# A change to a kernel

A Trainium2 kernel in raw Bass. Each change is traced through the code before it is run; then its result is given, and at the end why.

## The inputs

From the reference program:

~~~python
kernel_name = 'mk_conv_seq_d2_conv_nchw16_4f304d'
~~~

The reference program's inputs, by name, type and shape:

~~~text
x: float32 [8, 16, 512, 512]
L0_conv_alpha_param: float32 []
L0_conv_beta_param: float32 []
L1_conv_alpha_param: float32 []
L1_conv_beta_param: float32 []
~~~

## The kernel

This version passes the check below.

~~~python
from contextlib import ExitStack
import concourse.bass as bass
from concourse import mybir
ALU = mybir.AluOpType
ACT = mybir.ActivationFunctionType
F32 = mybir.dt.float32
F32R = mybir.dt.float32r
I32 = mybir.dt.int32
AX = mybir.AxisListType
P = 128
IMAGES = 8
STRIDE = 124
CLASSES = 4
TAIL_ROWS = P // IMAGES
UNIT = 3
PAD = 2
STEPS = 10
LAYERS = 2
DT = 0.01
EPS = 1e-6
LN2 = 0.6931471805599453
SAFE_MAX = 9.7
SMOOTH = {-1: 1, 0: 2, 1: 1}
SLOPE = {-1: -1, 1: 1}
SMOOTH2 = {-2: 1, -1: 4, 0: 6, 1: 4, 2: 1}
SMOOTH_SLOPE = {-2: -1, -1: -2, 1: 2, 2: 1}
SLOPE2 = {-2: 1, 0: -2, 2: 1}
FIELDS = {
    "b": (SLOPE, SMOOTH, 1 / 8),
    "r": (SLOPE2, SMOOTH2, 1 / 64),
    "a": (SMOOTH, SLOPE, 1 / 8),
    "q": (SMOOTH_SLOPE, SMOOTH_SLOPE, 1 / 64),
    "p": (SMOOTH2, SLOPE2, 1 / 64),
}
BANDS = [(f, w) for f, (_, cols, _) in FIELDS.items() for w in sorted(set(cols.values()))]
def curvature_flow(nc, x, alphas, betas, out):
    n_images, rows, cols = x.shape
    groups = n_images // IMAGES
    slots = CLASSES * IMAGES + 1
    tail = slots - 1
    units = slots // UNIT
    layer_units = units * STEPS
    width = cols + 2 * PAD
    tail_row = STRIDE * CLASSES
    assert slots % UNIT == 0 and units % 2 == 1 and layer_units % 2 == 0
    assert tail_row + TAIL_ROWS == rows and n_images % IMAGES == 0
    saved = nc.dram_tensor("layer_input", (P, slots, cols), F32).ap()
    with ExitStack() as ctx:
        def sb(name, shape, dt=F32):
            return ctx.enter_context(nc.sbuf_tensor(name, shape, dt))
        def sem(name):
            return ctx.enter_context(nc.semaphore(name))
        U = sb("state", [P, slots, width])
        HI = [sb(f"state_hi{i}", [P, UNIT, width], F32R) for i in range(2)]
        LO = [sb(f"state_lo{i}", [P, UNIT, width], F32R) for i in range(2)]
        W = sb("bands", [P, 2, len(BANDS), P], F32R)
        base = sb("bases", [P, 2, len(FIELDS), P])
        kinds = ["bs", "bb", "rs", "aa", "qq", "g", "rk"]
        work = sb("work", [P, 2 * len(kinds) * UNIT, cols])
        buf = {k: [work[:, (2 * i + h) * UNIT:(2 * i + h + 1) * UNIT, :] for h in range(2)]
               for i, k in enumerate(kinds)}
        BS, BB, RS, AA, QQ, G, RK = (buf[k] for k in kinds)
        stage = work[:, 0:slots, :]
        params = sb("params", [P, 4])
        factor = sb("factors", [P, LAYERS, 6])
        cur = sb("factors_of_layer", [P, 6])
        peak = sb("peaks", [P, CLASSES + 1])
        peak_all = sb("peaks_of_all_rows", [P, CLASSES + 1])
        peak1 = sb("peak", [P, 1])
        clip_flag = sb("clip_flag", [P, 1], I32)
        def bank(name):
            return ctx.enter_context(nc.psum_tensor(name, [P, cols], F32))
        PB, PR = [bank("ps_b")] * 2, [bank("ps_r")] * 2
        PA, PQ, PP = ([bank(f"ps_{f}{i}") for i in range(2)] for f in "aqp")
        PS = {"b": PB, "r": PR, "a": PA, "q": PQ, "p": PP}
        zeroed = sem("zeroed")
        based = sem("based")
        banded = sem("banded")
        params_in = sem("params_in")
        setup = sem("setup")
        loading = sem("loading")
        loaded = sem("loaded")
        peaked = sem("peaked")
        peak_reduced = sem("peak_reduced")
        flag_made = sem("flag_made")
        factors_set = sem("factors_set")
        staging = sem("staging")
        staged = sem("staged")
        scaled = sem("scaled")
        blended = sem("blended")
        storing = sem("storing")
        state_saved = sem("state_saved")
        hi_made = sem("hi_made")
        split_made = sem("split_made")
        ready = {f: sem(f"{f}_ready") for f in FIELDS}
        clipped = sem("clipped")
        b_read, r_read = sem("b_read"), sem("r_read")
        a_squared, q_squared = sem("a_squared"), sem("q_squared")
        a_read, q_read, p_read = sem("a_read"), sem("q_read"), sem("p_read")
        g_made = sem("g_made")
        t1_made, t2_made = sem("t1_made"), sem("t2_made")
        k_numer = sem("k_numer")
        d_squared, k_logged, k_recip = sem("d_squared"), sem("k_logged"), sem("k_recip")
        h_logged, h_powered, h_logged2, h_recip = (sem(n) for n in ("h_logged", "h_powered", "h_logged2", "h_recip"))
        h_sum1, h_numer = sem("h_sum1"), sem("h_numer")
        k_scaled, k_clipped = sem("k_scaled"), sem("k_clipped")
        h_scaled, h_clipped = sem("h_scaled"), sem("h_clipped")
        d_summed, d_clipped = sem("d_summed"), sem("d_clipped")
        added, updated = sem("added"), sem("updated")
        moving = sem("moving")
        exchanged = sem("exchanged")
        SPLIT0 = 4
        BANK1, BANK2 = 1, 2
        BUF = 2
        EXCH = units - 3
        block = ctx.enter_context(nc.Block())
        @block.sync
        def _(sp):
            for n, v in enumerate([*alphas, *betas]):
                sp.dma_start(params[:, n:n + 1], v.partition_broadcast(P)).then_inc(params_in, 16)
            sp.sem_inc(exchanged, EXCH)
            sp.sem_inc(state_saved, 1)
            sp.wait_ge(zeroed, 2)
            def exchange(m, s0):
                n = 0
                def move(dst, src):
                    nonlocal n
                    sp.dma_start(dst, src).then_inc(moving, 16)
                    n += 1
                if m < 3:
                    k = min(UNIT, IMAGES - UNIT * m)
                    move(U[0:1, s0:s0 + k, :], U[1:2, s0:s0 + k, :])
                if m == 2:
                    move(U[126:128, 0:1, :], U[2:4, IMAGES:IMAGES + 1, :])
                if m >= 3:
                    k = min(UNIT, tail - UNIT * m)
                    up = s0 - IMAGES
                    move(U[126:128, bass.ds(up, k), :], U[2:4, bass.ds(s0, k), :])
                    down = s0 - 1
                    move(U[0:2, bass.ds(down, UNIT), :], U[124:126, bass.ds(down - IMAGES, UNIT), :])
                if m == units - 1:
                    for i in range(IMAGES):
                        t0, s = TAIL_ROWS * i, tail - IMAGES + i
                        move(U[t0:t0 + 2, tail, :], U[124:126, s, :])
                        move(U[126:128, s, :], U[t0 + 2:t0 + 4, tail, :])
                    move(U[TAIL_ROWS - 1:P:TAIL_ROWS, tail, :], U[TAIL_ROWS - 2:P:TAIL_ROWS, tail, :])
                sp.wait_ge(moving, 16 * n)
                sp.sem_clear(moving)
                sp.sem_inc(exchanged, 1)
            def all_steps(layer_no):
                with sp.Fori(0, STEPS) as step:
                    first = layer_no * layer_units + step * units
                    for m in range(3):
                        sp.wait_ge(updated, first + (m + 1 + BUF))
                        exchange(m, UNIT * m)
                    with sp.Fori(3, units - 1) as m:
                        sp.wait_ge(updated, first + m + (1 + BUF))
                        exchange(3, m * UNIT)
                    sp.wait_ge(updated, first + (units + BUF))
                    exchange(units - 1, UNIT * (units - 1))
            with sp.Fori(0, groups) as g:
                im0 = g * IMAGES
                def image_rows(dst, src, own):
                    pairs = []
                    for c in range(CLASSES):
                        lo, hi = (0 if c == 0 else 2, P - 2) if own else (0, P)
                        pairs.append((dst[lo:hi, c * IMAGES:(c + 1) * IMAGES, :],
                                      src[bass.ds(im0, IMAGES), c * STRIDE + lo:c * STRIDE + hi, :].rearrange("i r c -> r i c")))
                    lo = 2 if own else 0
                    for i in range(IMAGES):
                        pairs.append((dst[TAIL_ROWS * i + lo:TAIL_ROWS * (i + 1), tail, :],
                                      src[im0 + i, tail_row + lo:rows, :]))
                    return pairs
                data = U[:, :, PAD:PAD + cols]
                pairs = image_rows(data, x, False)
                for a, b in pairs:
                    sp.dma_start(a, b).then_inc(loading, 16)
                sp.wait_ge(loading, 16 * len(pairs))
                sp.sem_clear(loading)
                sp.sem_inc(loaded, 1)
                for layer in range(LAYERS):
                    all_steps(g * LAYERS + layer)
                    pairs = image_rows(stage, x, False) if layer == 0 else [(stage, saved)]
                    for a, b in pairs:
                        sp.dma_start(a, b).then_inc(staging, 16)
                    sp.wait_ge(staging, 16 * len(pairs))
                    sp.sem_clear(staging)
                    sp.sem_inc(staged, 1)
                    sp.wait_ge(blended, (g * LAYERS + layer) * (CLASSES + 1) + (CLASSES + 2))
                    pairs = [(saved, data)] if layer == 0 else [(b, a) for a, b in image_rows(data, out, True)]
                    for a, b in pairs:
                        sp.dma_start(a, b).then_inc(storing, 16)
                    sp.wait_ge(storing, 16 * len(pairs))
                    sp.sem_clear(storing)
                    sp.sem_inc(state_saved, 1)
        @block.gpsimd
        def _(pool):
            pool.memset(U[:, :, 0:PAD], 0.0).then_inc(zeroed, 1)
            pool.memset(U[:, :, PAD + cols:width], 0.0).then_inc(zeroed, 1)
            pool.wait_ge(zeroed, 2)
            pool.sem_inc(k_numer, BUF)
            pool.sem_inc(updated, BUF)
            count = 0
            def chain(ins):
                nonlocal count
                ins.then_inc(based, 1)
                count += 1
                pool.wait_ge(based, count)
            for f, (taps, _, scale) in enumerate(FIELDS.values()):
                m = base[:, 0, f, :]
                chain(pool.memset(m, 0.0))
                for d, tap in taps.items():
                    chain(pool.affine_select(out=m, in_=m, compare_op=ALU.not_equal, fill=tap * scale, base=-d,
                                             pattern=[[-1, P]], channel_multiplier=1))
                blocks = base[:, 1, f, :].rearrange("p (b c) -> p b c", b=IMAGES)
                chain(pool.affine_select(out=blocks, in_=m.rearrange("p (b c) -> p b c", b=IMAGES),
                                         compare_op=ALU.is_ge, fill=0.0, base=0,
                                         pattern=[[-TAIL_ROWS, IMAGES], [0, TAIL_ROWS]], channel_multiplier=1))
                chain(pool.affine_select(out=blocks, in_=blocks,
                                         compare_op=ALU.is_ge, fill=0.0, base=TAIL_ROWS - 1,
                                         pattern=[[TAIL_ROWS, IMAGES], [0, TAIL_ROWS]], channel_multiplier=-1))
            def slots_of(k):
                return (k % units) * UNIT
            def split(n, h):
                s = slots_of(n)
                u = U[:, bass.ds(s, UNIT), :]
                pool.wait_ge(exchanged, n + 1)
                pool.wait_ge(ready["p"], n * UNIT + (SPLIT0 - UNIT))
                pool.tensor_copy(HI[h][:], u).then_inc(hi_made, 1)
                pool.wait_ge(hi_made, n + 1)
                pool.tensor_tensor(LO[h][:], u, HI[h][:].bitcast(F32), ALU.subtract).then_inc(split_made, 1)
            def k_numerator(n, h):
                pool.wait_ge(p_read, n * UNIT + (UNIT + BANK2))
                pool.tensor_tensor(RS[h], RS[h], QQ[h], ALU.subtract).then_inc(k_numer, 1)
            def update(n, h):
                s = slots_of(n)
                inner = U[:, bass.ds(s, UNIT), PAD + 1:PAD + cols - 1]
                pool.wait_ge(d_clipped, n + 1)
                pool.tensor_tensor(inner, inner, RK[h][:, :, 1:cols - 1], ALU.add).then_inc(added, 1)
                pool.wait_ge(added, n + 1)
                pool.tensor_copy(U[:, bass.ds(s, UNIT), PAD:PAD + cols:cols - 1],
                                 U[:, bass.ds(s, UNIT), PAD + 1:PAD + cols - 1:cols - 3]).then_inc(updated, 1)
            with pool.Fori(0, groups) as g:
                pool.wait_ge(loaded, g + 1)
                pool.wait_ge(peaked, (g + 1) * (CLASSES + 1))
                pool.partition_all_reduce(peak_all[:], peak[:], P, bass.bass_isa.ReduceOp.max).then_inc(peak_reduced, 1)
                with pool.Fori(0, LAYERS) as layer:
                    n0 = (g * LAYERS + layer) * layer_units
                    pool.wait_ge(blended, (g * LAYERS + layer) * (CLASSES + 1) + 1)
                    split(n0, 0)
                    split(n0 + 1, 1)
                    k_numerator(n0, 0)
                    split(n0 + 2, 0)
                    pool.wait_ge(state_saved, g * LAYERS + layer + 1)
                    with pool.Fori(n0 + 2, n0 + (layer_units - 2), 2) as k:
                        for h in range(2):
                            k_numerator(k + (h - 1), 1 - h)
                            update(k + (h - 2), h)
                            split(k + (h + 1), 1 - h)
                    k = n0 + layer_units
                    k_numerator(k - 3, 1)
                    update(k - 4, 0)
                    split(k - 1, 1)
                    k_numerator(k - 2, 0)
                    update(k - 3, 1)
                    k_numerator(k - 1, 1)
                    update(k - 2, 0)
                    update(k - 1, 1)
        @block.tensor
        def _(pe):
            pe.wait_ge(banded, 2)
            pe.sem_inc(ready["p"], SPLIT0)
            bank_free = {"b": b_read, "r": r_read, "a": a_read, "q": q_read, "p": p_read}
            def unit(n, h, last):
                pe.wait_ge(split_made, n + 1)
                for j in range(UNIT):
                    kind = 1 if last and j == UNIT - 1 else 0
                    t = n * UNIT + j
                    half = (h + j) % 2
                    for f, (_, taps, _) in FIELDS.items():
                        pe.wait_ge(bank_free[f], t + 1)
                        ps = PS[f][half]
                        parts = [(d, w, part[h]) for d, w in taps.items() for part in (HI, LO)]
                        for i, (d, w, part) in enumerate(parts):
                            mm = pe.matmul(ps[:], W[:, kind, BANDS.index((f, w)), :],
                                           part[:, j, PAD + d:PAD + d + cols],
                                           start=(i == 0), stop=(i == len(parts) - 1))
                        mm.then_inc(ready[f], 1)
            with pe.Fori(0, groups * LAYERS * layer_units, 2 * units) as n0:
                with pe.Fori(n0, n0 + (units - 1), 2) as n:
                    unit(n, 0, False)
                    unit(n + 1, 1, False)
                unit(n0 + (units - 1), 0, True)
                with pe.Fori(n0 + units, n0 + (2 * units - 1), 2) as n:
                    unit(n, 1, False)
                    unit(n + 1, 0, False)
                unit(n0 + (2 * units - 1), 1, True)
        @block.scalar
        def _(act):
            act.preload_act_table_set("natural_log_exp_and_others")
            act.sem_inc(b_read, BANK1)
            act.sem_inc(r_read, BANK1)
            def squares(n, h, j, clip):
                t = n * UNIT + j
                half = (h + j) % 2
                if clip:
                    act.wait_ge(clipped, t + 1)
                else:
                    act.wait_ge(ready["b"], t + 1)
                if j == 0:
                    act.wait_ge(h_scaled, n + 1)
                act.activation(BS[h][:, j, :], PS["b"][half][:], ACT.Copy)
                act.activation(BB[h][:, j, :], PS["b"][half][:], ACT.Square).then_inc(b_read, 1)
                if not clip:
                    act.wait_ge(ready["r"], t + 1)
                if j == 0:
                    act.wait_ge(d_summed, n + 1)
                act.activation(RS[h][:, j, :], PS["r"][half][:], ACT.Copy).then_inc(r_read, 1)
                if not clip:
                    act.wait_ge(ready["a"], t + 1)
                act.activation(AA[h][:, j, :], PS["a"][half][:], ACT.Square).then_inc(a_squared, 1)
                if not clip:
                    act.wait_ge(ready["q"], t + 1)
                if j == 0:
                    act.wait_ge(k_numer, n + 1)
                act.activation(QQ[h][:, j, :], PS["q"][half][:], ACT.Square).then_inc(q_squared, 1)
            def k_chain(n, h, i):
                if i == 0:
                    act.wait_ge(g_made, n * UNIT + UNIT)
                    act.wait_ge(updated, n + 1)
                    act.activation(RK[h], G[h], ACT.Square, bias=1.0).then_inc(d_squared, 1)
                if i == 1:
                    act.wait_ge(d_squared, n + 1)
                    act.activation(RK[h], RK[h], ACT.Ln, bias=EPS).then_inc(k_logged, 1)
                if i == 2:
                    act.wait_ge(k_logged, n + 1)
                    act.activation(RK[h], RK[h], ACT.Exp, scale=-1.0).then_inc(k_recip, 1)
            def h_chain(n, h, i):
                if i == 0:
                    act.wait_ge(d_squared, n + 1)
                    act.activation(G[h], G[h], ACT.Ln, bias=1.0 + EPS).then_inc(h_logged, 1)
                if i == 1:
                    act.wait_ge(h_logged, n + 1)
                    act.activation(G[h], G[h], ACT.Exp, scale=1.5, bias=LN2).then_inc(h_powered, 1)
                if i == 2:
                    act.wait_ge(h_powered, n + 1)
                    act.activation(G[h], G[h], ACT.Ln, bias=EPS).then_inc(h_logged2, 1)
                if i == 3:
                    act.wait_ge(h_logged2, n + 1)
                    act.activation(G[h], G[h], ACT.Exp, scale=-1.0).then_inc(h_recip, 1)
            def unit(n, h, clip):
                squares(n, h, 0, clip)
                k_chain(n - 1, 1 - h, 0)
                k_chain(n - 1, 1 - h, 1)
                h_chain(n - 1, 1 - h, 0)
                squares(n, h, 1, clip)
                k_chain(n - 1, 1 - h, 2)
                h_chain(n - 1, 1 - h, 1)
                h_chain(n - 1, 1 - h, 2)
                squares(n, h, 2, clip)
                h_chain(n - 1, 1 - h, 3)
            def layer_steps(n0, clip):
                for j in range(UNIT):
                    squares(n0, 0, j, clip)
                with act.Fori(n0 + 1, n0 + (layer_units - 1), 2) as n:
                    unit(n, 1, clip)
                    unit(n + 1, 0, clip)
                unit(n0 + (layer_units - 1), 1, clip)
                for i in range(3):
                    k_chain(n0 + (layer_units - 1), 1, i)
                for i in range(4):
                    h_chain(n0 + (layer_units - 1), 1, i)
            with act.Fori(0, groups) as g:
                act.wait_ge(flag_made, g + 1)
                clips = act.value_load(clip_flag[0:1, 0:1], min_val=0, max_val=1)
                with act.Fori(0, LAYERS) as layer:
                    n0 = (g * LAYERS + layer) * layer_units
                    with act.If(clips == 0):
                        layer_steps(n0, False)
                    with act.Else():
                        layer_steps(n0, True)
                    act.wait_ge(staged, g * LAYERS + layer + 1)
                    for c in range(CLASSES + 1):
                        part = stage[:, c * IMAGES:min((c + 1) * IMAGES, slots), :]
                        act.activation(part, part, ACT.Copy, scale=0.3).then_inc(scaled, 1)
        @block.vector
        def _(dve):
            for s, v in ((a_read, BANK2), (q_read, BANK2), (p_read, BANK2), (h_scaled, BUF), (d_summed, BUF)):
                dve.sem_inc(s, v)
            dve.wait_ge(based, sum(len(t[0]) + 3 for t in FIELDS.values()))
            for kind in range(2):
                for i, (f, w) in enumerate(BANDS):
                    last = dve.tensor_scalar(W[:, kind, i, :], base[:, kind, list(FIELDS).index(f), :], float(w), None, ALU.mult)
                last.then_inc(banded, 1)
            dve.wait_ge(params_in, 16 * 2 * LAYERS)
            dve.scalar_tensor_tensor(out=peak[:, 0:4], in0=params[:], scalar=-1.0, in1=params[:],
                                     op0=ALU.mult, op1=ALU.max).then_inc(setup, 1)
            dve.wait_ge(setup, 1)
            for layer in range(LAYERS):
                for i in range(2):
                    for j, v in enumerate((DT, 5 * DT, -5 * DT)):
                        last = dve.tensor_scalar(factor[:, layer, 3 * i + j:3 * i + j + 1],
                                                 peak[:, i * LAYERS + layer:i * LAYERS + layer + 1], v, None, ALU.mult)
            last.then_inc(setup, 1)
            dve.wait_ge(setup, 2)
            dve.sem_inc(blended, 1)
            def products(n, h, j, clip):
                t = n * UNIT + j
                half = (h + j) % 2
                if clip:
                    for f in FIELDS:
                        dve.wait_ge(ready[f], t + (1 + SPLIT0 if f == "p" else 1))
                        last = dve.tensor_scalar(PS[f][half][:], PS[f][half][:], 10.0, -10.0, ALU.min, ALU.max)
                    last.then_inc(clipped, 1)
                bs, bb, rs, aa, gg = (x[h][:, j, :] for x in (BS, BB, RS, AA, G))
                dve.wait_ge(a_squared, t + 1)
                dve.tensor_tensor(bs, PS["a"][half][:], bs, ALU.mult).then_inc(a_read, 1)
                dve.tensor_tensor(gg, aa, bb, ALU.add).then_inc(g_made, 1)
                dve.wait_ge(q_squared, t + 1)
                dve.wait_ge(a_read, t + (1 + BANK2))
                dve.scalar_tensor_tensor(out=bs, in0=bs, scalar=-2.0, in1=PS["q"][half][:],
                                         op0=ALU.mult, op1=ALU.mult).then_inc(q_read, 1)
                dve.scalar_tensor_tensor(out=aa, in0=aa, scalar=1.0, in1=rs, op0=ALU.add, op1=ALU.mult).then_inc(t2_made, 1)
                dve.wait_ge(ready["p"], t + (1 + SPLIT0))
                dve.scalar_tensor_tensor(out=bb, in0=bb, scalar=1.0, in1=PS["p"][half][:],
                                         op0=ALU.add, op1=ALU.mult).then_inc(t1_made, 1)
                dve.tensor_tensor(rs, PS["p"][half][:], rs, ALU.mult).then_inc(p_read, 1)
            def finish(n, h, i):
                if i == 0:
                    dve.wait_ge(t2_made, n * UNIT + UNIT)
                    dve.wait_ge(t1_made, n * UNIT + UNIT)
                    dve.tensor_tensor(BB[h], BB[h], AA[h], ALU.add).then_inc(h_sum1, 1)
                if i == 1:
                    dve.wait_ge(k_numer, n + (1 + BUF))
                    dve.wait_ge(k_recip, n + 1)
                    dve.scalar_tensor_tensor(out=RS[h], in0=RS[h], scalar=cur[:, 0:1], in1=RK[h],
                                             op0=ALU.mult, op1=ALU.mult).then_inc(k_scaled, 1)
                    dve.wait_ge(h_sum1, n + 1)
                    dve.tensor_tensor(BB[h], BB[h], BS[h], ALU.add).then_inc(h_numer, 1)
                    dve.wait_ge(k_scaled, n + 1)
                    dve.tensor_scalar(RS[h], RS[h], cur[:, 1:2], cur[:, 2:3], ALU.min, ALU.max).then_inc(k_clipped, 1)
                if i == 2:
                    dve.wait_ge(h_numer, n + 1)
                    dve.wait_ge(h_recip, n + 1)
                    dve.scalar_tensor_tensor(out=RK[h], in0=BB[h], scalar=cur[:, 3:4], in1=G[h],
                                             op0=ALU.mult, op1=ALU.mult).then_inc(h_scaled, 1)
                    dve.wait_ge(h_scaled, n + (1 + BUF))
                    dve.tensor_scalar(RK[h], RK[h], cur[:, 4:5], cur[:, 5:6], ALU.min, ALU.max).then_inc(h_clipped, 1)
                    dve.wait_ge(h_clipped, n + 1)
                    dve.wait_ge(k_clipped, n + 1)
                    dve.tensor_tensor(RK[h], RK[h], RS[h], ALU.add).then_inc(d_summed, 1)
                    dve.wait_ge(d_summed, n + (1 + BUF))
                    dve.tensor_scalar(RK[h], RK[h], DT, -DT, ALU.min, ALU.max).then_inc(d_clipped, 1)
            def unit(n, h, clip):
                for j in range(UNIT):
                    products(n, h, j, clip)
                    finish(n - 1, 1 - h, j)
            def layer_steps(n0, clip):
                for j in range(UNIT):
                    products(n0, 0, j, clip)
                with dve.Fori(n0 + 1, n0 + (layer_units - 1), 2) as n:
                    unit(n, 1, clip)
                    unit(n + 1, 0, clip)
                unit(n0 + (layer_units - 1), 1, clip)
                for i in range(3):
                    finish(n0 + (layer_units - 1), 1, i)
                if not clip:
                    dve.sem_inc(clipped, layer_units * UNIT)
            with dve.Fori(0, groups) as g:
                dve.wait_ge(loaded, g + 1)
                for c in range(CLASSES + 1):
                    dve.tensor_reduce(peak[:, c:c + 1], U[:, c * IMAGES:min((c + 1) * IMAGES, slots), :], AX.XY, ALU.max,
                                      apply_absolute_value=True).then_inc(peaked, 1)
                dve.wait_ge(peak_reduced, g + 1)
                dve.tensor_reduce(peak1[:], peak_all[:], AX.X, ALU.max).then_inc(setup, 1)
                dve.wait_ge(setup, g + 3)
                dve.tensor_scalar(clip_flag[:], peak1[:], SAFE_MAX, None, ALU.is_gt).then_inc(flag_made, 1)
                dve.wait_ge(flag_made, g + 1)
                clips = dve.value_load(clip_flag[0:1, 0:1], min_val=0, max_val=1)
                with dve.Fori(0, LAYERS) as layer:
                    n0 = (g * LAYERS + layer) * layer_units
                    dve.tensor_copy(cur[:], factor[:, layer, :]).then_inc(factors_set, 1)
                    dve.wait_ge(factors_set, g * LAYERS + layer + 1)
                    with dve.If(clips == 0):
                        layer_steps(n0, False)
                    with dve.Else():
                        layer_steps(n0, True)
                    for c in range(CLASSES + 1):
                        s0, s1 = c * IMAGES, min((c + 1) * IMAGES, slots)
                        part = U[:, s0:s1, PAD:PAD + cols]
                        dve.wait_ge(scaled, (g * LAYERS + layer) * (CLASSES + 1) + (c + 1))
                        dve.scalar_tensor_tensor(out=part, in0=part, scalar=0.7, in1=stage[:, s0:s1, :],
                                                 op0=ALU.mult, op1=ALU.add).then_inc(blended, 1)
def kernel(x, L0_conv_alpha_param, L0_conv_beta_param, L1_conv_alpha_param, L1_conv_beta_param):
    import numpy as _np
    import concourse.bacc as _bacc
    from concourse import mybir as _mybir
    from concourse.bass_utils import run_bass_kernel_spmd as _run
    nc = _bacc.Bacc("TRN2", target_bir_lowering=False, num_devices=1)
    x = _np.ascontiguousarray(x)
    images = x.reshape((-1,) + x.shape[2:])
    arrays = {"x": images}
    for name, v in (("alpha0", L0_conv_alpha_param), ("alpha1", L1_conv_alpha_param),
                    ("beta0", L0_conv_beta_param), ("beta1", L1_conv_beta_param)):
        arrays[name] = _np.ascontiguousarray(v).reshape(1)
    f32 = _mybir.dt.float32
    aps = {n: nc.dram_tensor(n, a.shape, f32, kind="ExternalInput").ap() for n, a in arrays.items()}
    out = nc.dram_tensor("out", images.shape, f32, kind="ExternalOutput").ap()
    curvature_flow(nc, aps["x"], [aps["alpha0"], aps["alpha1"]], [aps["beta0"], aps["beta1"]], out)
    r = _run(nc, [arrays], core_ids=[0])
    return r.results[0]["out"].reshape(x.shape)
~~~

## The check

Each version is built for the chip and then run in the instruction-level simulator with its race detector on. The run must end, and the outputs must be finite and agree with the reference within bounds. A version can fail by a data race, a semaphore race, a deadlock, NaN or inf, wrong values, a read of memory that it has not written, or a refusal by the build. The simulator fills memory that was never written with NaN and refuses most reads of bytes that still belong to an earlier tile.

## Change 1, to the kernel above

~~~diff
--- before.py
+++ after.py
@@ -4,7 +4,6 @@
 ALU = mybir.AluOpType
 ACT = mybir.ActivationFunctionType
 F32 = mybir.dt.float32
-F32R = mybir.dt.float32r
 I32 = mybir.dt.int32
 AX = mybir.AxisListType
 P = 128
@@ -20,19 +19,20 @@
 EPS = 1e-6
 LN2 = 0.6931471805599453
 SAFE_MAX = 9.7
+ONE = {0: 1}
 SMOOTH = {-1: 1, 0: 2, 1: 1}
 SLOPE = {-1: -1, 1: 1}
 SMOOTH2 = {-2: 1, -1: 4, 0: 6, 1: 4, 2: 1}
 SMOOTH_SLOPE = {-2: -1, -1: -2, 1: 2, 2: 1}
 SLOPE2 = {-2: 1, 0: -2, 2: 1}
 FIELDS = {
-    "b": (SLOPE, SMOOTH, 1 / 8),
-    "r": (SLOPE2, SMOOTH2, 1 / 64),
-    "a": (SMOOTH, SLOPE, 1 / 8),
-    "q": (SMOOTH_SLOPE, SMOOTH_SLOPE, 1 / 64),
-    "p": (SMOOTH2, SLOPE2, 1 / 64),
+    "b": (SLOPE, "v", ONE, 1 / 8),
+    "r": (SLOPE2, "v", SMOOTH, 1 / 64),
+    "a": (SMOOTH, "d", ONE, 1 / 8),
+    "q": (SMOOTH_SLOPE, "v", SLOPE, 1 / 64),
+    "p": (SMOOTH2, "d", SLOPE, 1 / 64),
 }
-BANDS = [(f, w) for f, (_, cols, _) in FIELDS.items() for w in sorted(set(cols.values()))]
+BANDS = [(f, w) for f, (_, _, cols, _) in FIELDS.items() for w in sorted(set(cols.values()))]
 def curvature_flow(nc, x, alphas, betas, out):
     n_images, rows, cols = x.shape
     groups = n_images // IMAGES
@@ -51,9 +51,10 @@
         def sem(name):
             return ctx.enter_context(nc.semaphore(name))
         U = sb("state", [P, slots, width])
-        HI = [sb(f"state_hi{i}", [P, UNIT, width], F32R) for i in range(2)]
-        LO = [sb(f"state_lo{i}", [P, UNIT, width], F32R) for i in range(2)]
-        W = sb("bands", [P, 2, len(BANDS), P], F32R)
+        wide = cols + 2
+        pair_sums = [sb(f"pair_sums{i}", [P, wide + 1]) for i in range(2)]
+        VD = {x: sb(x, [P, UNIT, wide]) for x in "vd"}
+        W = sb("bands", [P, 2, len(BANDS), P])
         base = sb("bases", [P, 2, len(FIELDS), P])
         kinds = ["bs", "bb", "rs", "aa", "qq", "g", "rk"]
         work = sb("work", [P, 2 * len(kinds) * UNIT, cols])
@@ -90,8 +91,8 @@
         blended = sem("blended")
         storing = sem("storing")
         state_saved = sem("state_saved")
-        hi_made = sem("hi_made")
-        split_made = sem("split_made")
+        pair_made = sem("pair_made")
+        vd_made = sem("vd_made")
         ready = {f: sem(f"{f}_ready") for f in FIELDS}
         clipped = sem("clipped")
         b_read, r_read = sem("b_read"), sem("r_read")
@@ -109,7 +110,7 @@
         added, updated = sem("added"), sem("updated")
         moving = sem("moving")
         exchanged = sem("exchanged")
-        SPLIT0 = 4
+        SLOTS0 = 3
         BANK1, BANK2 = 1, 2
         BUF = 2
         EXCH = units - 3
@@ -198,7 +199,6 @@
             pool.memset(U[:, :, 0:PAD], 0.0).then_inc(zeroed, 1)
             pool.memset(U[:, :, PAD + cols:width], 0.0).then_inc(zeroed, 1)
             pool.wait_ge(zeroed, 2)
-            pool.sem_inc(k_numer, BUF)
             pool.sem_inc(updated, BUF)
             count = 0
             def chain(ins):
@@ -206,7 +206,7 @@
                 ins.then_inc(based, 1)
                 count += 1
                 pool.wait_ge(based, count)
-            for f, (taps, _, scale) in enumerate(FIELDS.values()):
+            for f, (taps, _, _, scale) in enumerate(FIELDS.values()):
                 m = base[:, 0, f, :]
                 chain(pool.memset(m, 0.0))
                 for d, tap in taps.items():
@@ -221,17 +221,27 @@
                                          pattern=[[TAIL_ROWS, IMAGES], [0, TAIL_ROWS]], channel_multiplier=-1))
             def slots_of(k):
                 return (k % units) * UNIT
-            def split(n, h):
-                s = slots_of(n)
-                u = U[:, bass.ds(s, UNIT), :]
-                pool.wait_ge(exchanged, n + 1)
-                pool.wait_ge(ready["p"], n * UNIT + (SPLIT0 - UNIT))
-                pool.tensor_copy(HI[h][:], u).then_inc(hi_made, 1)
-                pool.wait_ge(hi_made, n + 1)
-                pool.tensor_tensor(LO[h][:], u, HI[h][:].bitcast(F32), ALU.subtract).then_inc(split_made, 1)
-            def k_numerator(n, h):
-                pool.wait_ge(p_read, n * UNIT + (UNIT + BANK2))
-                pool.tensor_tensor(RS[h], RS[h], QQ[h], ALU.subtract).then_inc(k_numer, 1)
+            def filter_columns(n, h, j):
+                t = n * UNIT + j
+                s = slots_of(n) + j
+                if j == 0:
+                    pool.wait_ge(exchanged, n + 1)
+                def u(start, count):
+                    return U[:, bass.ds(s, 1), start:start + count].rearrange("p a c -> p (a c)")
+                v, d, pair = VD["v"][:, j, :], VD["d"][:, j, :], pair_sums[(h + j) % 2]
+                pool.tensor_tensor(pair[:], u(0, wide + 1), u(1, wide + 1), ALU.add).then_inc(pair_made, 1)
+                pool.wait_ge(ready["p"], t + (1 + SLOTS0 - UNIT))
+                pool.tensor_tensor(d, u(2, wide), u(0, wide), ALU.subtract).then_inc(vd_made, 1)
+                pool.wait_ge(pair_made, t + 1)
+                pool.tensor_tensor(v, pair[:, 0:wide], pair[:, 1:wide + 1], ALU.add).then_inc(vd_made, 1)
+            def unit(k, h, with_update, last=False):
+                if not last:
+                    filter_columns(k + 1, 1 - h, 0)
+                if with_update:
+                    update(k - 2, h)
+                if not last:
+                    filter_columns(k + 1, 1 - h, 1)
+                    filter_columns(k + 1, 1 - h, 2)
             def update(n, h):
                 s = slots_of(n)
                 inner = U[:, bass.ds(s, UNIT), PAD + 1:PAD + cols - 1]
@@ -247,44 +257,37 @@
                 with pool.Fori(0, LAYERS) as layer:
                     n0 = (g * LAYERS + layer) * layer_units
                     pool.wait_ge(blended, (g * LAYERS + layer) * (CLASSES + 1) + 1)
-                    split(n0, 0)
-                    split(n0 + 1, 1)
-                    k_numerator(n0, 0)
-                    split(n0 + 2, 0)
+                    filter_columns(n0, 0, 0)
+                    filter_columns(n0, 0, 1)
+                    filter_columns(n0, 0, 2)
+                    unit(n0, 0, False)
+                    unit(n0 + 1, 1, False)
                     pool.wait_ge(state_saved, g * LAYERS + layer + 1)
                     with pool.Fori(n0 + 2, n0 + (layer_units - 2), 2) as k:
-                        for h in range(2):
-                            k_numerator(k + (h - 1), 1 - h)
-                            update(k + (h - 2), h)
-                            split(k + (h + 1), 1 - h)
-                    k = n0 + layer_units
-                    k_numerator(k - 3, 1)
-                    update(k - 4, 0)
-                    split(k - 1, 1)
-                    k_numerator(k - 2, 0)
-                    update(k - 3, 1)
-                    k_numerator(k - 1, 1)
-                    update(k - 2, 0)
-                    update(k - 1, 1)
+                        unit(k, 0, True)
+                        unit(k + 1, 1, True)
+                    unit(n0 + (layer_units - 2), 0, True)
+                    unit(n0 + (layer_units - 1), 1, True, last=True)
+                    update(n0 + (layer_units - 2), 0)
+                    update(n0 + (layer_units - 1), 1)
         @block.tensor
         def _(pe):
             pe.wait_ge(banded, 2)
-            pe.sem_inc(ready["p"], SPLIT0)
+            pe.sem_inc(ready["p"], SLOTS0)
             bank_free = {"b": b_read, "r": r_read, "a": a_read, "q": q_read, "p": p_read}
             def unit(n, h, last):
-                pe.wait_ge(split_made, n + 1)
                 for j in range(UNIT):
                     kind = 1 if last and j == UNIT - 1 else 0
                     t = n * UNIT + j
+                    pe.wait_ge(vd_made, t * 2 + 2)
                     half = (h + j) % 2
-                    for f, (_, taps, _) in FIELDS.items():
+                    for f, (_, x, taps, _) in FIELDS.items():
                         pe.wait_ge(bank_free[f], t + 1)
                         ps = PS[f][half]
-                        parts = [(d, w, part[h]) for d, w in taps.items() for part in (HI, LO)]
-                        for i, (d, w, part) in enumerate(parts):
+                        for i, (d, w) in enumerate(taps.items()):
                             mm = pe.matmul(ps[:], W[:, kind, BANDS.index((f, w)), :],
-                                           part[:, j, PAD + d:PAD + d + cols],
-                                           start=(i == 0), stop=(i == len(parts) - 1))
+                                           VD[x][:, j, 1 + d:1 + d + cols],
+                                           start=(i == 0), stop=(i == len(taps) - 1))
                         mm.then_inc(ready[f], 1)
             with pe.Fori(0, groups * LAYERS * layer_units, 2 * units) as n0:
                 with pe.Fori(n0, n0 + (units - 1), 2) as n:
@@ -385,7 +388,7 @@
                         act.activation(part, part, ACT.Copy, scale=0.3).then_inc(scaled, 1)
         @block.vector
         def _(dve):
-            for s, v in ((a_read, BANK2), (q_read, BANK2), (p_read, BANK2), (h_scaled, BUF), (d_summed, BUF)):
+            for s, v in ((a_read, BANK2), (q_read, BANK2), (p_read, BANK2), (h_scaled, BUF), (d_summed, BUF), (k_numer, BUF)):
                 dve.sem_inc(s, v)
             dve.wait_ge(based, sum(len(t[0]) + 3 for t in FIELDS.values()))
             for kind in range(2):
@@ -409,7 +412,7 @@
                 half = (h + j) % 2
                 if clip:
                     for f in FIELDS:
-                        dve.wait_ge(ready[f], t + (1 + SPLIT0 if f == "p" else 1))
+                        dve.wait_ge(ready[f], t + (1 + SLOTS0 if f == "p" else 1))
                         last = dve.tensor_scalar(PS[f][half][:], PS[f][half][:], 10.0, -10.0, ALU.min, ALU.max)
                     last.then_inc(clipped, 1)
                 bs, bb, rs, aa, gg = (x[h][:, j, :] for x in (BS, BB, RS, AA, G))
@@ -421,7 +424,7 @@
                 dve.scalar_tensor_tensor(out=bs, in0=bs, scalar=-2.0, in1=PS["q"][half][:],
                                          op0=ALU.mult, op1=ALU.mult).then_inc(q_read, 1)
                 dve.scalar_tensor_tensor(out=aa, in0=aa, scalar=1.0, in1=rs, op0=ALU.add, op1=ALU.mult).then_inc(t2_made, 1)
-                dve.wait_ge(ready["p"], t + (1 + SPLIT0))
+                dve.wait_ge(ready["p"], t + (1 + SLOTS0))
                 dve.scalar_tensor_tensor(out=bb, in0=bb, scalar=1.0, in1=PS["p"][half][:],
                                          op0=ALU.add, op1=ALU.mult).then_inc(t1_made, 1)
                 dve.tensor_tensor(rs, PS["p"][half][:], rs, ALU.mult).then_inc(p_read, 1)
@@ -430,6 +433,8 @@
                     dve.wait_ge(t2_made, n * UNIT + UNIT)
                     dve.wait_ge(t1_made, n * UNIT + UNIT)
                     dve.tensor_tensor(BB[h], BB[h], AA[h], ALU.add).then_inc(h_sum1, 1)
+                    dve.wait_ge(p_read, n * UNIT + (UNIT + BANK2))
+                    dve.tensor_tensor(RS[h], RS[h], QQ[h], ALU.subtract).then_inc(k_numer, 1)
                 if i == 1:
                     dve.wait_ge(k_numer, n + (1 + BUF))
                     dve.wait_ge(k_recip, n + 1)
~~~

### Trace

**Step 1. Hunks in order.**
- `F32R` removed.
- `FIELDS` becomes (row taps, "v"/"d", column taps, scale); `BANDS` has 8 entries (b1, r2, a1, q2, p2).
- `HI`/`LO` replaced by `pair_sums` (two of [P, cols+3]) and a single-buffered `VD` ([P, 3, cols+2] twice); `W` is fp32.
- Semaphores `pair_made`, `vd_made` replace `hi_made`, `split_made`; `SLOTS0 = 3`.
- Pool: `k_numer` seed and `k_numerator` removed; `split` replaced by `filter_columns`, `unit`; schedule rewritten.
- PE: waits `vd_made >= 2t+2`; matmuls read `VD`.
- DVE: seeds `k_numer`; `ready["p"]` waits use `SLOTS0`; `finish(…,0)` computes `RS - QQ`.

**Step 2. Arithmetic.** `pair[i] = U[i]+U[i+1]`, i up to wide, so the last read is U[wide+1] = U[cols+3] = width−1, in bounds. `v[i] = U[i]+2U[i+1]+U[i+2]` and `d[i] = U[i+2]-U[i]` are centred on i+1. Output column c has centre PAD+c = c+2, so VD index c+1, which matches `1 + d`. SMOOTH∗SMOOTH = 1,4,6,4,1; SMOOTH∗SLOPE = −1,−2,0,2,1; SLOPE∗SLOPE = 1,0,−2,0,1. All five fields keep their column filters.

**Step 3. Build and space.** `slots` = 33, `units` = 11, `layer_units` = 110, `EXCH` = 8. Pool operands are all SBUF; matmul operands are both fp32, each output one bank as before. Four [3, width] buffers give way to two [3, wide] plus two rows, and `W` shrinks from 14 bands to 8, so SBUF use falls. `update` is defined after `unit` but before the first call.

**Step 4. VD overwrite against PE reads.** Slot t writes `VD[:, j]`, last read by slot t−3. Pool waits `ready["p"] >= t+1`. With seed 3, after slot s the value is 3+s+1; s = t−3 gives t+1. The Trainium skill, "PSUM — Partial Sum Buffer", states that matmuls start and complete in program order, and p is the last field, so that increment covers every read of both v and d. t = 0, 1, 2 need 1, 2, 3, met by the seed that PE posts after `banded`. The `v` write follows the same wait on the queue. PE's `vd_made >= 2t+2` counts both writes of slot t.

**Step 5. pair_sums.** Buffer (h+j)%2 equals t%2, since h = n%2 and 3n+j ≡ n+j. `pair` for slot t is written before any wait of slot t; its last reader is `v` of slot t−2. Question: is that write ordered after the read? Pool has by then passed slot t−1's wait `ready["p"] >= t`, meaning p of slot t−4 finished, so `vd_made >= 2(t−4)+2`; this covers only v(t−4). The `pair_made` wait covers pair(t−1). No semaphore names v(t−2). The two are same-engine instructions with at least three instructions between. The Trainium skill, "GPSIMD Engine Reference", states that each Q7 core works on its own 16 partitions and begins the next instruction when its share of the previous one is finished; both access the same partitions from the same core, so the write follows the read. The read of `pair` by `v` is closed by `pool.wait_ge(pair_made, t + 1)`.

**Step 6. Pool order.** For k from n0: filter(k+1,0), update(k−2), filter(k+1,1), filter(k+1,2). Filters run for n0 … n0+109 (`unit(n0+108)` filters n0+109; the last skips). Updates: loop k = n0+2 … n0+107 gives n0 … n0+105, the tail units give n0+106, n0+107, then n0+108, n0+109. Parity: update(k−2, h) with h = k%2 is right. Each count is 110 per layer.

**Step 7. Exchange waits.** filter(n,0) waits `exchanged >= n+1`; seed 8, so exchange(n−8) is done, which needs update(n−8). Pool has issued updates through n−4 before filter(n,0), so no cycle arises. Slots of unit n were last updated by n−11. Their top halo is moved by `down` of exchange for the same unit or the next (n−11, n−10); their bottom halo by `up = s0 - 8`, from units n−11+2 and n−11+3 = n−8. The wait covers exactly that. For m = 8, 9, 10 the bottom halos come from exchange(10) of the previous step: n = 19 (m = 8) needs exchange 11, past 10. Filters j = 1, 2 follow the same wait. The exchange of update(n−3), which may run during filter(n,1..2), touches slots of units n−6 to n−3 modulo 11. Take m = 1 in flight at n with m = 4: it moves slots 3–5; filter reads 12–14. Exchange m = 10 (slots 21–32) runs against filters of m = 2 or so (slots 6–11). Disjoint. Does a filter finish before exchange writes its halo? Exchange(e) with `down` writes slots s0−1 … s0+1 after update(e), far behind filter(e); `up` targets older units.

**Step 8. Deadlock check, Pool–PE–ACT–DVE.** update(k−2) waits `d_clipped >= k−1`, from finish(k−2,2), which follows products(k−1,2). That needs slot (k−1,2) matmuls, whose filter came in unit(k−2). Before it Pool runs filter(k+1,0), waiting for p of slot (k,0). PE at (k,0) needs `b_read`, `r_read` from squares(k−1,2), and a/q/p banks freed by products(k−1,1). squares(k−1,2) follows k_chain(k−2,0), needing `updated >= k−1`, that is update(k−4), issued in unit(k−2). Satisfied. PE at (k,1), needed by filter(k+1,1), needs squares(k,0), which waits `h_scaled`, `d_summed`, `k_numer >= k+1`: seed 2 plus finish(k−2), all available without further Pool work. PE at (k,2) needs squares(k,1), after k_chain(k−1,0) waiting `updated >= k`, update(k−3), already issued. It also needs `g_made >= 3k`, from products(k−1,2). With clip, squares wait for DVE `clipped`, whose own waits are PE's ready counts; the earlier DVE products and finish calls in front of it wait for `a_squared`, `q_squared`, `k_recip` and `h_recip` counts that come earlier on ACT's queue. No cycle.

**Step 9. Prologue.** unit(n0+1) filters n0+2, needing PE through (n0+1,2), hence squares(n0+1,1) and k_chain(n0,0) with `updated >= n0+1`; value is n0+2. `RK[0]`, `BS` and the others alias `stage`; the chain through `scaled` → `blended` → Pool → PE → ACT orders ACT's scaling and the DVE reads, as Pool's `blended` wait precedes filter(n0). filter(n0+2) needs `exchanged >= n0+3`, long met.

**Step 10. Moved k numerator.** finish(n,0) waits `p_read >= 3n+5`: seed 2 plus slots through 3n+2, so the `rs` writes are complete. `QQ[h]` was written by ACT; DVE already waited `q_squared >= t+1` in products for each slot of unit n. The consumer waits `k_numer >= n+3` in finish(n,1). ACT rewrites `QQ[h]` at unit n+2 after `k_numer >= n+3`, and `RS[h]` after `d_summed`. The seed is now a DVE `sem_inc` at the start, ahead of all DVE increments; ACT's first waits (1, 2) are met by it in one step. The neighbour `BB + AA` touches other buffers. DVE's p wait t+4 equals 3+t+1.

**Step 11. Semaphore identity.** `vd_made` and `pair_made` are incremented only by Pool, `ready["p"]` only by PE with its seed first. Each wait value maps to one increment. `vd_made` grows at 2 per slot, double the largest former rate; the Trainium skill does not say what limit a semaphore value has.

**Step 12. Weighing.** No certain fault was found. The riskiest new access is the single-buffered `VD` write, closed by `pool.wait_ge(ready["p"], t + (1 + SLOTS0 - UNIT))`. Next is the `pair` write-after-read, resting on per-core order on Pool, which a strict race detector could flag as a data race. The `vd_made` range is a lesser risk. The forecast is a pass.

Verdict before the run: it passes the check (chance of passing: 66 in 100).

### Result

The version passed the check.

## Why change 1 passed

A near version failed with a data race:

~~~text
RaceCondition: Single-core race (core 0)
WRITE(pair_sums) without proper synchronization with prior op READ(pair_sums) which is Pool instruction #45, but this WRITE is only synchronized with Pool instructions through #43.
Prior Instruction I-631 :  PL TensorTensor wait:S[pair_made]>=R[Pool_tmp_628] out=[dt.float32@v0_set:[[514, 128], [1, 514]]] in=[dt.float32@pair_sums_set:[[515, 128], [1, 514]], dt.float32@pair_sums_set+1:[[515, 128], [1, 514]]] op=AluOpType.add  update:S[vd_made]++1
[cut]
~~~

From that version to this one (the hunks that bear on the fault; 10 others are left out):

~~~diff
--- before.py
+++ after.py
@@ -54,9 +53,7 @@
         U = sb("state", [P, slots, width])
         wide = cols + 2
-        pair = sb("pair_sums", [P, wide + 1])
-        VD = {x: [sb(f"{x}{i}", [P, wide]) for i in range(2)] for x in "vd"}
-        HI = {x: sb(f"{x}_hi", [P, UNIT, wide], F32R) for x in "vd"}
-        LO = {x: sb(f"{x}_lo", [P, UNIT, wide], F32R) for x in "vd"}
-        W = sb("bands", [P, 2, len(BANDS), P], F32R)
+        pair_sums = [sb(f"pair_sums{i}", [P, wide + 1]) for i in range(2)]
+        VD = {x: sb(x, [P, UNIT, wide]) for x in "vd"}
+        W = sb("bands", [P, 2, len(BANDS), P])
         base = sb("bases", [P, 2, len(FIELDS), P])
         kinds = ["bs", "bb", "rs", "aa", "qq", "g", "rk"]
@@ -234,25 +229,18 @@
                 def u(start, count):
                     return U[:, bass.ds(s, 1), start:start + count].rearrange("p a c -> p (a c)")
-                v, d = VD["v"][(h + j) % 2], VD["d"][(h + j) % 2]
+                v, d, pair = VD["v"][:, j, :], VD["d"][:, j, :], pair_sums[(h + j) % 2]
                 pool.tensor_tensor(pair[:], u(0, wide + 1), u(1, wide + 1), ALU.add).then_inc(pair_made, 1)
-                pool.tensor_tensor(d[:], u(2, wide), u(0, wide), ALU.subtract).then_inc(vd_made, 1)
+                pool.wait_ge(ready["p"], t + (1 + SLOTS0 - UNIT))
+                pool.tensor_tensor(d, u(2, wide), u(0, wide), ALU.subtract).then_inc(vd_made, 1)
                 pool.wait_ge(pair_made, t + 1)
-                pool.tensor_tensor(v[:], pair[:, 0:wide], pair[:, 1:wide + 1], ALU.add).then_inc(vd_made, 1)
-            def low_parts(n, h, j):
-                pool.wait_ge(hi_made, n * UNIT + (j + 1))
-                for x in "vd":
-                    pool.tensor_tensor(LO[x][:, j, :], VD[x][(h + j) % 2][:], HI[x][:, j, :].bitcast(F32),
-                                       ALU.subtract).then_inc(lo_made, 1)
+                pool.tensor_tensor(v, pair[:, 0:wide], pair[:, 1:wide + 1], ALU.add).then_inc(vd_made, 1)
             def unit(k, h, with_update, last=False):
-                filter_columns(k, h, 2)
-                low_parts(k, h, 1)
                 if not last:
                     filter_columns(k + 1, 1 - h, 0)
-                low_parts(k, h, 2)
                 if with_update:
                     update(k - 2, h)
                 if not last:
                     filter_columns(k + 1, 1 - h, 1)
-                    low_parts(k + 1, 1 - h, 0)
+                    filter_columns(k + 1, 1 - h, 2)
             def update(n, h):
                 s = slots_of(n)
~~~

The fragile access is the rewrite of `pair_sums`. The only wait of its own slot in front of it is `pool.wait_ge(exchanged, n + 1)` at j = 0, which reaches Pool only through update(n−8).

The near version had one buffer, so slot t's pair add overwrote what slot t−1's `v` add reads. The last covering wait, `pool.wait_ge(pair_made, t + 1)` of slot t−1, names only that slot's pair add. The message fits: the read is Pool #45 and synchronisation reaches #43, likely the pair add two instructions earlier, with `d` between. The writer is cut, likely the next slot's pair add.

The deciding rule comes from the message: a Pool write after a Pool read of the same bytes needs a wait or an explicit drain whose coverage, counted "through" an instruction number, includes the reader.

Here `pair_sums[(h + j) % 2]` alternates as t % 2, so the last reader is `v` of slot t−2. Slot t−1's `pair_made` wait names a pair add issued after that reader, and it precedes slot t's write.

The Trainium skill, "GPSIMD Engine Reference", is looser than the message: each core starts the next instruction after finishing its share. Both accesses use the same partitions; the chip was not run.

The single `VD` is closed by `pool.wait_ge(ready["p"], t + (1 + SLOTS0 - UNIT))`: 3 + (t−3) + 1 = t+1.

The trace in hindsight. The `pair` risk was closed by a wrong cause. Step 5 relied on per-core order ("so the write follows the read"), which the near version's message does not accept. It noted that the `pair_made` wait covers pair(t−1) but missed that this add is issued after v(t−2). Step 12 repeats "resting on per-core order". Step 5's premise that each core has its own fixed 16 partitions is false as a rule: the cores are counted from the operand's start partition, and the fixed map is only the case of start 0, which these 128-partition operands happen to be. Step 5's "written before any wait of slot t" is false at j = 0, where `pool.wait_ge(exchanged, n + 1)` comes first; that wait does not reach v(t−2). Step 4 closed `VD` correctly.

Step 3, "from 14 bands": 2+3+2+4+2 = 13.

Step 9, "`RK[0]` … alias `stage`": `RK[0]` is `work` rows 36–38, `stage` is rows 0–32; aliasing ends at `G[0]`.

The pass settles both doubts of step 12 in the simulator: the `pair` race and the `vd_made` range.

To carry over. When a Pool scratch buffer is rewritten with no wait in front of the write, find its last Pool reader and check that the coverage of a wait already passed includes that reader, for example because it names that reader or a Pool compute instruction issued after it, or that an explicit Pool drain stands between; the race detector here did not accept queue order alone. Alternating two buffers let the previous slot's existing wait supply that cover.
